# A change to a kernel

A Trainium2 kernel in raw Bass for eight cores. Each change is traced through the code before it is run; then its result is given, and at the end why.

## The inputs

From the reference program:

~~~python
kernel_name = 'mk_hybrid_d1_jaxref_r8_25d5ce'
~~~

The reference program's inputs, by name, type and shape, before any split over the cores:

~~~text
L0_attn_a_x: float32 [2, 1024, 128]
L0_attn_a_w_qkv: float32 [8, 16, 48]
L0_attn_a_w_proj: float32 [8, 16, 16]
L0_attn_a_b_proj: float32 [128]
L0_attn_b_ln1_g: float32 [128]
L0_attn_b_ln1_b: float32 [128]
L0_attn_b_w_qkv: float32 [128, 384]
L0_attn_b_b_qkv: float32 [384]
L0_attn_b_w_out: float32 [128, 128]
L0_attn_b_b_out: float32 [128]
L0_attn_b_ln2_g: float32 [128]
L0_attn_b_ln2_b: float32 [128]
L0_attn_b_w1: float32 [128, 512]
L0_attn_b_b1: float32 [512]
L0_attn_b_w2: float32 [512, 128]
L0_attn_b_b2: float32 [128]
L0_ffn_router_w: float32 [8, 128]
L0_ffn_w1: float32 [8, 512, 128]
L0_ffn_b1: float32 [8, 512]
L0_ffn_w2: float32 [8, 128, 512]
L0_ffn_b2: float32 [8, 128]
~~~

## The kernel

This version passes the check below. Parts that the changes do not touch are left out, as marked.

~~~python
from contextlib import ExitStack
import numpy as np
import concourse.bass as bass
from concourse import mybir
F32 = mybir.dt.float32
F32R = mybir.dt.float32r
BF16 = mybir.dt.bfloat16
ALU = mybir.AluOpType
ACT = mybir.ActivationFunctionType
AX = mybir.AxisListType.X
P = 128
B, N, CORES = 2, 1024, 8
OWN = B * N // CORES
BK = 64
TQ = OWN + BK
NT = N // P
H, D = 16, 8
SCALE = float(D) ** -0.5
EPS = 1e-5
PAIRS, QUADS = H // 2, H // 4
E, FF = 8, 512
LATE_EXPERTS = 2
FC = FF // P
WINDOWS = OWN // BK
K_PARTS = (0, 0, 0, 1, 1, 2)
Q_PARTS = (0, 1, 2, 0, 1, 0)
NR = len(K_PARTS)
PAIR_ROWS = 2 * D
STACK = NR * PAIR_ROWS
MAX_PARTS = 2
MAXROWS = slice(STACK, STACK + MAX_PARTS)
OWN_AT = BK
COLS0 = ((0, OWN_AT, P), (1, OWN_AT + P, P), (2, 0, BK))
COLS1 = ((0, 0, P), (1, P, P))
FIRST = dict(ident=P, wk0=STACK, wq0=2 * STACK)
SECOND = dict(wq=2 * P, wk=P, wv=P)
LATER = dict(wpa=P, bpa=P, rw=E, b1e=E * FC, colb=12, maskh=H, hm=2,
             wqkvb=3 * P, bvb=P, bob=P, b2b=P, wob=P, w1b=FF, w2b=FC * P)
HALVES = dict(identb=P, less=P, lessk=2 * STACK, lessq=2 * STACK, selk=3 * STACK, selq=3 * STACK, causal=P, tri=E * E)
SELECTS = dict(selk2=3 * STACK, selq2=3 * STACK, selk3=3 * STACK, selq3=3 * STACK)
LN1G, LN1B, LN2G, LN2B, BQ, BKC, B1C = 0, 1, 2, 3, 4, 5, 6
STEPS = NT
ON_CHIP = 4
THROUGH_DRAM = ((ON_CHIP, PAIRS),)
STACKS_IN = 16 * 6
MAX_AT = ((1, 4, 7, 11, 14), (2, 4, 8, 12, 14))
TURN_AT = (12, 11)
VALUES_AT = ((0, 5, 8, 12), (3, 6, 10, 11))
NORM_AT = 15
AHEAD_OF = ((1, 3), (1, 4), (2, 0), (2, 1), (2, 2))
FIRST_PAIR = {2: [("max", 1, 2)], 3: [("v", 0)], 4: [("max", 1, 3)], 6: [("max", 1, 4)], 8: [("v", 1)],
# ... lines 52 to 74 left out
AHEAD = [("max", 0, 0), ("max", 0, 1), ("all_k", 1), ("all_q",), ("less_k", 1, 0), ("less_k", 1, 1), ("max", 0, 2),
         ("less_q", 1), ("less_k", 2, 0), ("less_k", 2, 1), ("max", 0, 3), ("less_q", 2), ("max", 0, 4),
         ("stack",), ("turn", 0), ("max", 1, 0), ("max", 1, 1)]
MAIN = AHEAD + [x for p in range(PAIRS) for i in range(2 * STEPS) for x in extras(p, i)]
SLOTTED = [x for x in MAIN if x[0] in ("max", "turn", "norm", "kstack", "qstack")]
def slot_of(item):
    return SLOTTED.index(item) % 2
def max_number(p, c):
    return sum(x[0] == "max" for x in SLOTTED[:SLOTTED.index(("max", p, c)) + 1])
def offsets(sizes):
    at, found = 0, {}
    for name, n in sizes.items():
        found[name] = (at, at + n)
        at += n
    return found, at
def build(nc, dram, out):
    with ExitStack() as ctx:
        def sb(name, shape, dt=F32, stack=ctx):
            return stack.enter_context(nc.sbuf_tensor(name, shape, dt))
        sems = {}
        def S(name):
            if name not in sems:
                sems[name] = ctx.enter_context(nc.semaphore(name))
            return sems[name]
        def packed(name, sizes, dt):
            found, total = offsets(sizes)
            whole = sb(name, [P, total], dt)
            return whole, {k: whole[:, a:b] for k, (a, b) in found.items()}
# ... lines 103 to 110 left out
        wpa, bpa, rw, colb, maskh, hm = (c2[k] for k in ("wpa", "bpa", "rw", "colb", "maskh", "hm"))
# ... lines 112 to 117 left out
        SELK, SELQ = ({1: first_sel} | {p: c5[f"{name}{p}"].rearrange("p (s m) -> p s m", s=3) for p in range(2, ON_CHIP)}
# ... lines 119 to 122 left out
        X = sb("X", [P, NT, P])
        XN = sb("XN", [P, NT, P])
        HN = sb("HN", [P, 3, P])
# ... lines 126 to 136 left out
        XT = sb("XT", [P, N])
        WR = [sb(f"WR{j}", [P, 2, FF]) for j in range(2)]
        WH = sb("WH", [P, E, 2, FF], F32R)
        WL = sb("WL", [P, E, 2, FF], F32R)
        with ExitStack() as one:
            KA = sb("KA", [P, PAIRS, N], BF16, one)
            QZ = sb("QZ", [P, PAIRS, 2, TQ], BF16, one)
            QH = sb("QH", [P, PAIRS, 2, BK], BF16, one)
            Vs = sb("Vs", [P, NT, H, D + 1], F32, one)
            OT = sb("OT", [P, QUADS, TQ], F32, one)
# ... lines 147 to 153 left out
            EX = (even, odd)
            mx = sb("mx", [P, 2, 5], F32, one)
            mparts = sb("mparts", [P, 2, 5, MAX_PARTS], BF16, one)
        with ExitStack() as two:
            XH = sb("XH", [P, TQ], F32R, two)
            XL = sb("XL", [P, TQ], F32R, two)
            CB = sb("CB", [P, E, TQ], F32, two)
            L = sb("L", [P, 3, E], F32, two)
# ... lines 162 to 172 left out
            with ExitStack() as hidden:
                G = [sb(f"G{j}", [P, FC, TQ], F32, hidden) for j in range(2)]
                GH = [sb(f"GH{j}", [P, FC, TQ], F32R, hidden) for j in range(2)]
                GL = [sb(f"GL{j}", [P, FC, TQ], F32R, hidden) for j in range(2)]
            QF = sb("QF", [P, OWN], F32, two)
            QM = sb("QM", [P, WINDOWS, H, BK], F32, two)
            KT = sb("KT", [P, TQ], F32, two)
            Vb = sb("Vb", [P, WINDOWS, H, 32], F32, two)
            PB = [sb(f"PB{j}", [P, 4, P], F32, two) for j in range(4)]
            PT = [sb(f"PT{j}", [P, 4, P], F32, two) for j in range(4)]
# ... lines 183 to 185 left out
        ps = ctx.enter_context(nc.psum_tensor("ps", [P, 8, 512], F32))
        SB, OB, MB = (0, 1, 2), 3, (4, 6)
        LAST = (6, 5, 7)
        BACK = (0, 6, 3)
        UB, YB, CBB, TB = (0, 1, 2, 3), (4, 5, 6, 7), 6, 7
        REST = slice(ON_CHIP * PAIR_ROWS, P)
        kst = nc.dram_tensor("kst", (3, PAIR_ROWS, PAIRS - ON_CHIP, N), BF16, kind="Internal").ap()
        qst = nc.dram_tensor("qst", (3, PAIR_ROWS, PAIRS - ON_CHIP, 2 * TQ), BF16, kind="Internal").ap()
        block = ctx.enter_context(nc.Block())
        LATE_TURNS = 2 * WINDOWS - 2
        WITH_HALO, ALONE = ((0, P), (1, P), (2, BK)), ((0, P), (1, P))
        NORM_TILES = dict(na=tuple((t, P) for t in range(NT)), n0=WITH_HALO, nb=WITH_HALO,
# ... lines 198 to 202 left out
        def norm_moments(ve, tag, src, i):
            t, n = NORM_TILES[tag][i]
            nc.vector.bn_stats(st[0:n, t, :], src(t, n)).then_inc(S("norm_stats"), 1)
        def norm_aggregate(ve, tag, i):
            t, n = NORM_TILES[tag][i]
            ve.wait_ge(S("norm_stats"), norm_at[tag] + i + 1)
            nc.vector.bn_aggr(mv[0:n, t, :], st[0:n, t, :]).then_inc(S("norm_moments"), 1)
        def norm_apply(ve, tag, x, dst, i, rstd_count):
            t, n = NORM_TILES[tag][i]
            ve.wait_ge(S("norm_rstd"), rstd_count)
            nc.vector.tensor_scalar(dst[0:n, t, :], x[0:n, t, :], mv[0:n, t, 0:1], rstd[0:n, t:t + 1],
                                    ALU.subtract, ALU.mult).then_inc(S(f"{tag}_normed"), 1)
        def of_x(t, n):
            return X[0:n, t, :]
        SUMS = dict(n0=(2, 4, 1), nb=(0, 1, 2), nb2=(0, 1), n1=(4, 5))
        def sums(tag):
            return lambda t, n: ps[0:n, SUMS[tag][t], 0:P]
        def put_residual(tag, src, t, n):
            nc.tensor.matmul(sums(tag)(t, n), ident[0:n, 0:n], src[0:n, t, :], start=True, stop=False, skip_group_check=True)
        def copy_sums(act, tag, dst, done):
            for i, (t, n) in enumerate(NORM_TILES[tag]):
                act.wait_ge(S("norm_stats"), norm_at[tag] + i + 1)
                nc.scalar.activation(dst[0:n, t, :], sums(tag)(t, n), ACT.Copy).then_inc(S(done), 1)
        RSTD_AT = dict(na=0, n0=2, nb=3, nb2=5, n1=6)
        def norm_vector(ve, tag, x, dst, ready, copied):
            tiles = NORM_TILES[tag]
            for i in range(len(tiles)):
                ve.wait_ge(S(ready), i + 1)
                norm_moments(ve, tag, sums(tag), i)
            for i in range(len(tiles)):
                norm_aggregate(ve, tag, i)
            norm_guard(ve, 0, len(tiles), norm_at[tag] + len(tiles), rstd, 1.0, EPS)
            for i in range(len(tiles)):
                ve.wait_ge(S(copied), i + 1)
                norm_apply(ve, tag, x, dst, i, RSTD_AT[tag] + 1)
        def norm_guard(ve, lo, hi, moments, to, scale, eps):
            ve.wait_ge(S("norm_moments"), moments)
            nc.vector.tensor_scalar(to[:, lo:hi], mv[:, lo:hi, 1], scale, eps, ALU.mult, ALU.add).then_inc(S("norm_guarded"), 1)
        def norm_power(g, lo, hi, number, to):
            g.wait_ge(S("norm_guarded"), number)
            nc.gpsimd.tensor_tensor(to[:, lo:hi], to[:, lo:hi], mhalf[:, lo:hi], ALU.pow).then_inc(S("norm_rstd"), 1)
        def keep_warm(n, bank=5):
            for _ in range(n):
                nc.tensor.matmul(ps[:, bank, :], warmth[:, 0:P], warmth[:, :], start=True, stop=True)
        def turn(pe, src, cols, bank, normed):
            for i, (t, at, n) in enumerate(cols):
                pe.wait_ge(S(normed), i + 1)
                last = nc.tensor.transpose(ps[:, bank, at:at + n], src[0:n, t, :], ident[0:n, 0:n])
            return last
        ROUTE_APART = 10
        WEIGHED = {2: (), 3: (), 4: (0, 1), 5: (2, 3), 6: (4, 5), 7: ()}
        BIAS_AT = (1, 1)
        COMBINE_AT = (2, 0)
        def split_weights(ve, e, half):
            ve.wait_ge(S(f"w_in{e % 2}"), 16 * (e // 2 + 1))
            nc.vector.tensor_copy(WH[:, e, half, :], WR[e % 2][:, half, :]).then_inc(S("w_high_late"), 1)
            ve.wait_ge(S("w_high_late"), 2 * (e - E + LATE_EXPERTS) + half + 1)
            nc.vector.tensor_tensor(WL[:, e, half, :], WR[e % 2][:, half, :], WH[:, e, half, :], ALU.subtract)\
              .then_inc(S("w_low_late"), 1)
        class Mixture:
            def __init__(self, m, number, cols, residual, normed, warm):
                self.m, self.r, self.cols, self.residual, self.normed, self.warm = m, number, cols, residual, normed, warm
                self.n = sum(n for _, _, n in cols)
                self.e0 = E * number
            def sem(self, name):
                return S(f"{self.m}_{name}")
            def first_highs(self, e):
                return (E - 1) * self.r + max(e, 1)
            def tensor(self, pe):
                n, e0 = self.n, self.e0
                def up(e):
                    for f in range(FC):
                        w = slice(f * P, (f + 1) * P)
                        if e:
                            pe.wait_ge(S("gelu_out"), FC * (e0 + e - 1) + f + 1)
                        for k, (a, x) in enumerate(((WH, XH), (WL, XH), (WH, XL))):
                            if e == 0 and f == 0 and k == 2:
                                pe.wait_ge(self.sem("xl"), 1)
                            ins = nc.tensor.matmul(ps[:, UB[f], 0:n], a[:, e, 0, w], x[:, 0:n],
                                                   start=(k == 0), stop=(k == 2))
                        ins.then_inc(S("up_done"), 1)
                        if (e, f) == COMBINE_AT:
                            pe.wait_ge(self.sem("weights"), 1)
                            for t, at, k in self.cols:
                                last = nc.tensor.transpose(ps[0:E, TB, at:at + k], comb[0:k, t, :], ident[0:k, 0:k])
                            last.then_inc(self.sem("combT_full"), 1)
                def down(e):
                    if e >= len(YB):
                        pe.wait_ge(S("y_weighed"), e0 + e - len(YB) + 1)
                    if YB[e % len(YB)] == CBB:
                        pe.wait_ge(self.sem("acc0"), 1)
                    y = ps[:, YB[e % len(YB)], 0:n]
                    def product(f, a, g, k):
                        return nc.tensor.matmul(y, a[:, e, 1, f * P:(f + 1) * P], g[e % 2][:, f, 0:n],
                                                start=(f == 0 and k == 0), stop=(f == FC - 1 and k == 2))
                    for half in range(2):
# ... lines 299 to 302 left out
                        if half:
                            pe.wait_ge(S("g_high_second"), e0 + e + 1)
                        elif e == 1:
                            pe.wait_ge(self.sem("g_high_one"), 1)
# ... lines 307 to 309 left out
                        for f in chunks:
                            product(f, WH, GH, 0)
                            product(f, WL, GH, 1)
                        pe.wait_ge(S("g_low"), 2 * (e0 + e) + half + 1)
                        for f in chunks:
                            ins = product(f, WH, GL, 2)
                    ins.then_inc(S("down_done"), 1)
                pe.wait_ge(S(self.residual), len(self.cols))
                for t, at, k in self.cols:
                    last = nc.tensor.transpose(ps[:, YB[0], at:at + k], X[0:k, t, :], ident[0:k, 0:k])
                last.then_inc(S("residual_turned"), 1)
                keep_warm(*self.warm)
                for i, (t, at, k) in enumerate(self.cols):
                    pe.wait_ge(S(self.normed), i + 1)
                    for bank in (CBB, TB):
                        last = nc.tensor.transpose(ps[:, bank, at:at + k], XN[0:k, t, :], ident[0:k, 0:k])
                last.then_inc(self.sem("turned"), 1)
                keep_warm(2)
                pe.wait_ge(self.sem("xt"), 1)
                for t, at, k in self.cols:
                    last = nc.tensor.matmul(ps[0:k, CBB, t * E:(t + 1) * E], XT[:, at:at + k], rw, start=True, stop=True)
                last.then_inc(self.sem("logits"), 1)
                pe.wait_ge(S("w_low"), 4)
                pe.wait_ge(self.sem("xh"), 1)
                up(0)
                for e in range(1, E + 1):
                    if e < E:
                        if self.r == 0 and e < E - LATE_EXPERTS:
                            pe.wait_ge(S("w_low"), 4 * e + 4)
                        elif self.r == 0:
                            pe.wait_ge(S("w_low_late"), 2 * (e - E + LATE_EXPERTS) + 2)
                        up(e)
                    down(e - 1)
                pe.wait_ge(S("gelu_out"), FC * (e0 + E))
                pe.wait_ge(self.sem("acc"), E - 1)
                for t, at, k in self.cols:
                    nc.tensor.matmul(sums("nb")(t, k), acc[:, at:at + k], ident, start=True, stop=False, skip_group_check=True)
                pe.wait_ge(S("y_weighed"), e0 + E)
                for t, at, k in self.cols:
                    nc.tensor.matmul(sums("nb")(t, k), yw[(E - 1) % 2][:, at:at + k], ident, start=False, stop=True,
                                     skip_group_check=True).then_inc(self.sem("y_turned"), 1)
            def scalar(self, act):
# ... lines 352 to 354 left out
                act.wait_ge(self.sem("turned"), 1)
                nc.scalar.activation(XH[:, 0:n], ps[:, TB, 0:n], ACT.Copy).then_inc(self.sem("xh"), 1)
                def gelu(e, f):
                    act.wait_ge(S("up_done"), FC * (e0 + e) + f + 1)
                    if e >= 2 and f == 0:
                        act.wait_ge(S("g_low"), 2 * (e0 + e) - 2)
                    nc.scalar.activation(G[e % 2][:, f, 0:n], ps[:, UB[f], 0:n], ACT.Gelu,
                                         bias=b1e[:, e, f:f + 1]).then_inc(S("gelu_out"), 1)
                def high(e, half):
                    f = 2 * half
                    act.wait_ge(S("gelu_out"), FC * (e0 + e) + f + 2)
                    if e >= 2 or self.r:
                        act.wait_ge(S("down_done"), e0 + e - 1)
                    nc.scalar.activation(GH[e % 2][:, f:f + 2, 0:n], G[e % 2][:, f:f + 2, 0:n], ACT.Copy)\
                      .then_inc(S("g_high_second") if half else self.sem("g_high_one"), 1)
# ... lines 370 to 378 left out
            def vector(self, ve):
                n, e0 = self.n, self.e0
                ve.wait_ge(self.sem("turned"), 1)
                nc.vector.tensor_copy(XT[:, 0:n], ps[:, CBB, 0:n]).then_inc(self.sem("xt"), 1)
                ve.wait_ge(self.sem("xt"), 1)
                ve.wait_ge(self.sem("xh"), 1)
                nc.vector.tensor_tensor(XL[:, 0:n], XT[:, 0:n], XH[:, 0:n], ALU.subtract).then_inc(self.sem("xl"), 1)
                def high(e):
                    if e >= 2:
                        ve.wait_ge(S("down_done"), e0 + e - 1)
                    ve.wait_ge(S("gelu_out"), FC * (e0 + e) + 2)
                    nc.vector.tensor_copy(GH[e % 2][:, 0:2, 0:n], G[e % 2][:, 0:2, 0:n]).then_inc(S("g_high_first"), 1)
                def low(e, half):
                    f = slice(2 * half, 2 * half + 2)
                    if e >= 2:
                        ve.wait_ge(S("down_done"), e0 + e - 1)
                    if half:
                        ve.wait_ge(S("g_high_second"), e0 + e + 1)
                    elif e == 1:
                        ve.wait_ge(self.sem("g_high_one"), 1)
                    else:
                        ve.wait_ge(S("g_high_first"), self.first_highs(e))
                    nc.vector.tensor_tensor(GL[e % 2][:, f, 0:n], G[e % 2][:, f, 0:n], GH[e % 2][:, f, 0:n], ALU.subtract)\
                      .then_inc(S("g_low"), 1)
                def weigh(e):
                    ve.wait_ge(S("down_done"), e0 + e + 1)
                    ve.wait_ge(self.sem("cb_in"), 16)
                    if e >= 2:
                        ve.wait_ge(self.sem("acc"), e - 1)
                    nc.vector.tensor_tensor(yw[e % 2][:, 0:n], ps[:, YB[e % len(YB)], 0:n], CB[:, e, 0:n], ALU.mult)\
                      .then_inc(S("y_weighed"), 1)
                self.route(ve, (lambda: high(0), lambda: low(0, 0)), lambda: low(0, 1))
                low(1, 0)
                low(1, 1)
                for e in range(2, E):
                    high(e)
                    low(e, 0)
                    if e == E - 1:
                        weigh(E - 2)
                    low(e, 1)
                    if e == 2:
                        ve.wait_ge(self.sem("bias_full"), 1)
                        ve.wait_ge(self.sem("xh"), 1)
                        nc.vector.tensor_tensor(acc[:, 0:n], acc[:, 0:n], ps[:, CBB, 0:n], ALU.add).then_inc(self.sem("acc0"), 1)
                    if self.r == 0 and e in (2, 3):
                        split_weights(ve, E - 1, e - 2)
# ... lines 425 to 427 left out
            def route(self, ve, first_half, second_half):
                done = self.sem("route")
                count = [0]
                def step(ins):
                    count[0] += 1
                    ins.then_inc(done, 1)
                    return count[0]
                nt = len(self.cols)
                ve.wait_ge(S("l_clear"), 1)
                ve.wait_ge(self.sem("logits"), 1)
                for t, _, k in self.cols:
                    ins = nc.vector.tensor_copy(L[0:k, t, :], ps[0:k, CBB, t * E:(t + 1) * E])
                filled = step(ins)
                l, tie, beat = L[:, 0:nt, :], ties[:, 0:nt], beats[:, 0:nt]
                mine = l.unsqueeze(3).broadcast_to([P, nt, E, E])
                theirs = l.unsqueeze(2).broadcast_to([P, nt, E, E])
                ve.wait_ge(done, filled)
                tied = step(nc.vector.tensor_tensor(tie, theirs, mine, ALU.is_equal))
                highest = step(nc.vector.tensor_reduce(lmax[:, 0:nt], l, AX, ALU.max))
                beaten = step(nc.vector.tensor_tensor(beat, theirs, mine, ALU.is_gt))
                ve.wait_ge(done, tied)
                lower = step(nc.vector.tensor_tensor(tie, tie, tri.unsqueeze(1).broadcast_to([P, nt, E, E]), ALU.mult))
                ve.wait_ge(done, highest)
                step(nc.vector.tensor_tensor(cres[:, 0:nt, :], l,
                                             lmax[:, 0:nt].unsqueeze(2).broadcast_to([P, nt, E]), ALU.subtract))
                ve.wait_ge(done, lower)
                beaten = step(nc.vector.tensor_tensor(beat, beat, tie, ALU.add))
                first_half[0]()
                ve.wait_ge(done, beaten)
                ranked = step(nc.vector.tensor_reduce(rank[:, 0:nt, :], beat, AX, ALU.add))
                first_half[1]()
                r, c = rank[:, 0:nt, :], comb[:, 0:nt, :]
                ve.wait_ge(done, ranked)
                chosen = step(nc.vector.scalar_tensor_tensor(c, r, 1.0, cres[:, 0:nt, :], ALU.is_equal, ALU.mult))
                ve.wait_ge(done, chosen)
                apart_at = step(nc.vector.tensor_reduce(apart[:, 0:nt], c, AX, ALU.add))
                assert apart_at == ROUTE_APART
                second_half()
                ratio = ratios[:, 0:nt]
                ve.wait_ge(self.sem("exps"), 1)
                total = step(nc.vector.tensor_scalar(lmax[:, 0:nt], ratio, 1.0, None, ALU.add))
                second = step(nc.vector.scalar_tensor_tensor(c, r, 1.0, ratio.unsqueeze(2).broadcast_to([P, nt, E]),
                                                             ALU.is_equal, ALU.mult))
                ve.wait_ge(done, total)
                inverse = step(nc.vector.reciprocal(lmax[:, 0:nt], lmax[:, 0:nt]))
                ve.wait_ge(done, second)
                both = step(nc.vector.scalar_tensor_tensor(c, r, 0.0, c, ALU.is_equal, ALU.add))
                ve.wait_ge(done, inverse)
                ve.wait_ge(done, both)
                nc.vector.tensor_tensor(c, c, lmax[:, 0:nt].unsqueeze(2).broadcast_to([P, nt, E]), ALU.mult)\
                  .then_inc(self.sem("weights"), 1)
            def sync(self, sp):
                combs = nc.dram_tensor(f"{self.m}_combs", (E, self.n), F32, kind="Internal").ap()
                sp.wait_ge(self.sem("combT"), 1)
                sp.dma_start(combs, combT[:, 0:self.n]).then_inc(self.sem("combs_out"), 16)
                sp.wait_ge(self.sem("combs_out"), 16)
                sp.dma_start(CB[:, :, 0:self.n], combs.unsqueeze(0).broadcast_to([P, E, self.n])).then_inc(self.sem("cb_in"), 16)
            def gpsimd(self, g):
                n, nt = self.n, len(self.cols)
                g.wait_ge(self.sem("route"), ROUTE_APART)
                nc.gpsimd.tensor_tensor(ratios[:, 0:nt], euler[:, 0:nt], apart[:, 0:nt], ALU.pow)\
                  .then_inc(self.sem("exps"), 1)
                g.wait_ge(self.sem("acc0"), 1)
                for e in range(E - 1):
                    g.wait_ge(S("y_weighed"), self.e0 + e + 1)
                    if e:
                        g.wait_ge(self.sem("acc"), e)
                    nc.gpsimd.tensor_tensor(acc[:, 0:n], acc[:, 0:n], yw[e % 2][:, 0:n], ALU.add).then_inc(self.sem("acc"), 1)
        mix0 = Mixture("m0", 0, COLS0, "x1", "n0_normed", (3, 5))
        mix1 = Mixture("m1", 1, COLS1, "x3", "n1_normed", (4, 6))
        @block.sync
        def _(sp):
            for i in range(2):
                sp.dma_start(X[:, 4 * i:4 * i + 4, :], dram["x"].rearrange("(t p) c -> p t c", p=P)[:, 4 * i:4 * i + 4, :])\
                  .then_inc(S(f"x_in{i}"), 16)
            sp.dma_start(first[:, :], dram["first"]).then_inc(S("first_in"), 16)
            sp.dma_start(second[:, :], dram["second"]).then_inc(S("second_in"), 16)
            sp.dma_start(halves[:, :], dram["halves"]).then_inc(S("halves_in"), 16)
            sp.dma_start(selects[:, :], dram["selects"]).then_inc(S("selects_in"), 16)
            sp.dma_start(KA[MAXROWS, :, :].rearrange("r a t -> r (a t)"), dram["ones"]).then_inc(S("ones_in"), 16)
            for part in range(3):
                for i in range(2):
                    sp.wait_ge(S(f"k_copied{i}"), part + 1)
                sp.dma_start(kst[part].rearrange("q a t -> a q t"), partk[REST, part, :]).then_inc(S("kst_out"), 16)
                sp.wait_ge(S("q_copied"), part + 1)
                sp.dma_start(qst[part].rearrange("q a n -> a q n"), partq[REST, part, :, :].rearrange("p j t -> p (j t)"))\
                  .then_inc(S("qst_out"), 16)
            sp.wait_ge(S("kst_out"), 3 * 16)
            sp.wait_ge(S("qst_out"), 3 * 16)
            for a, b in THROUGH_DRAM:
                row = 0
                for part, groups in ((0, 3), (1, 2), (2, 1)):
                    rows = PAIR_ROWS * groups
                    sp.dma_start(KA[row:row + rows, a:b, :].rearrange("r a t -> r (a t)"),
                                 kst[part, :, a - ON_CHIP:b - ON_CHIP, :].rearrange("q a t -> q (a t)").unsqueeze(0)
                                 .broadcast_to([groups, PAIR_ROWS, (b - a) * N])).then_inc(S(f"stacks_in{a}"), 16)
                    row += rows
                row = 0
                for parts in (3, 2, 1):
# ... lines 527 to 530 left out
                    row += rows
            sp.wait_ge(S("stacks_in4"), STACKS_IN)
            sp.dma_start(later[:, :], dram["later"]).then_inc(S("later_in"), 16)
            sp.dma_start(b2[:, :], dram["b2"]).then_inc(S("small_in"), 16)
            for e in range(E):
                if e >= 2:
                    sp.wait_ge(S("w_low"), 4 * (e - 1))
                sp.dma_start(WR[e % 2][:, :, :], dram["ffn_w"][e]).then_inc(S(f"w_in{e % 2}"), 16)
            mix0.sync(sp)
            mix1.sync(sp)
            for t in range(2):
                sp.wait_ge(S("m1_x"), t + 1)
                sp.dma_start(out[t * P:(t + 1) * P, :], X[:, t, :]).then_inc(S("stored"), 16)
            sp.wait_ge(S("stored"), 2 * 16)
        @block.gpsimd
        def _(g):
# ... lines 547 to 552 left out
            def split_weights(e):
                g.wait_ge(S(f"w_in{e % 2}"), 16 * (e // 2 + 1))
                for i in range(4):
                    c = (slice(None), i // 2, slice(256 * (i % 2), 256 * (i % 2) + 256))
                    wh, wl, raw = WH[:, e][c], WL[:, e][c], WR[e % 2][c]
                    nc.gpsimd.tensor_copy(wh, raw).then_inc(S("w_high"), 1)
                    g.wait_ge(S("w_high"), 4 * e + i + 1)
                    nc.gpsimd.tensor_tensor(wl, raw, wh, ALU.subtract).then_inc(S("w_low"), 1)
# ... lines 561 to 578 left out
            for w, h in ((1, slice(8, H)), (2, slice(0, H)), (3, slice(0, H))):
                nh = h.stop - h.start
                nc.gpsimd.tensor_tensor(QM[:, w, h, :], QF[:, w * BK:(w + 1) * BK].unsqueeze(1).broadcast_to([P, nh, BK]),
                                        maskh[:, h].unsqueeze(2).broadcast_to([P, nh, BK]), ALU.mult).then_inc(S("qm_late"), 1)
            g.wait_ge(S("hbv_set"), 1)
            g.wait_ge(S("vb_scaled"), 2)
            for w0, w1, bias in ((0, 1, hbv), (1, WINDOWS, bvb)):
                v = Vb[:, w0:w1, :, 0:D]
                nc.gpsimd.tensor_tensor(v, v, bias.rearrange("p (h d) -> p h d", h=H).unsqueeze(1)
                                        .broadcast_to([P, w1 - w0, H, D]), ALU.add).then_inc(S("vb_out"), 1)
            g.wait_ge(S("m0_x"), 2)
            g.wait_ge(S("norm_rstd"), RSTD_AT["nb"] + 2)
# ... lines 591 to 605 left out
        def _(act):
# ... lines 607 to 610 left out
            act.wait_ge(S("na_turned"), 1)
            nc.scalar.activation(XT[:, 0:512], ps[:, 0, :], ACT.Copy).then_inc(S("xt_first"), 1)
            for stage in range(3):
                for i in range(2):
# ... lines 615 to 618 left out
            def k_part(stage, i, ready):
                act.wait_ge(S("k_ready"), ready)
                nc.scalar.activation(partk[:, stage, 512 * i:512 * i + 512], ps[:, i, :], ACT.Copy).then_inc(S(f"k_copied{i}"), 1)
            def q_part(stage):
                act.wait_ge(S("q_ready"), stage + 1)
                nc.scalar.activation(partq[:, stage, :, :], ps[:, 2:4, 0:TQ], ACT.Copy).then_inc(S("q_copied"), 1)
# ... lines 625 to 635 left out
            def stack_out(p):
                bank = MB[slot_of(("kstack", p))]
                act.wait_ge(S("k_stacked"), p)
                nc.scalar.activation(KA[0:STACK, p, :], ps[0:STACK, bank:bank + 2, :].rearrange("p a n -> p (a n)"), ACT.Copy)\
                  .then_inc(S("ka_out"), 1)
            def v_out(i):
                act.wait_ge(S("vs_set"), 1)
                act.wait_ge(S("a_v"), i + 1)
                nc.scalar.activation(Vs[:, 4 * i:4 * i + 4, :, 0:D].rearrange("p m h d -> p (m h) d"),
                                     ps[:, OB, :].rearrange("p (m d) -> p m d", d=D), ACT.Copy).then_inc(S("v_out"), 1)
            def turned(p):
                bank = MB[slot_of(("turn", p))]
                act.wait_ge(S("turned"), p + 1)
                nc.scalar.activation(QZ[MAXROWS, p, :, OWN_AT:TQ],
                                     ps[MAXROWS, bank, :].rearrange("p (j n) -> p j n", j=2), ACT.Copy)
                nc.scalar.activation(QZ[MAXROWS, p, :, 0:BK],
                                     ps[MAXROWS, bank + 1, 0:P].rearrange("p (j n) -> p j n", j=2), ACT.Copy)\
                  .then_inc(S("turn_out"), 1)
            def values_out(q):
                act.wait_ge(S("pv_done"), STEPS * (q + 1))
                nc.scalar.activation(OT[:, q, :], ps[:, OB, 0:TQ], ACT.Copy).then_inc(S("o_out"), 1)
# ... lines 657 to 682 left out
            for t, at, n in COLS0:
                act.wait_ge(S("o_back"), t + 1)
                nc.scalar.activation(XT[:, at:at + n], ps[:, BACK[t], 0:n], ACT.Copy).then_inc(S("o_xt"), 1)
            nc.scalar.activation(warm[:, :], mhalf[:, 0:1], ACT.Gelu)
            copy_sums(act, "n0", X, "x1")
# ... lines 688 to 701 left out
            def b_exp(u):
                act.wait_ge(S("b_shifted"), u + 1)
                nc.scalar.activation(PB[u % 4][:, :, :], PB[u % 4][:, :, :], ACT.Exp).then_inc(S("b_exp"), 1)
            def b_pt(u):
                act.wait_ge(S("b_pturned"), u + 1)
                if u >= 4:
                    act.wait_ge(S("b_pv"), u - 3)
                nc.scalar.activation(PT[u % 4][:, :, :], ps[:, 4 + u % 2, :].rearrange("p (a n) -> p a n", a=4),
                                     ACT.Copy).then_inc(S("b_pt"), 1)
            def b_xt(t):
                act.wait_ge(S("ob_back"), t + 1)
                nc.scalar.activation(XT[:, t * P:(t + 1) * P], ps[:, 2 + t, 0:P], ACT.Copy).then_inc(S("ob_xt"), 1)
            def b_out(u):
                act.wait_ge(S("b_pv"), u + 1)
                w, i = u // 2, u % 2
                at = BK * (w % 2)
                nc.scalar.activation(OTb[:, w // 2, 2 * i:2 * i + 2, at:at + BK],
                                     ps[:, 6 + i, 0:2 * BK].rearrange("p (q n) -> p q n", q=2),
                                     ACT.Copy).then_inc(S("ob_out"), 1)
# ... lines 721 to 753 left out
        def _(ve):
# ... lines 755 to 768 left out
            ve.wait_ge(S("na_turned"), 2)
            nc.vector.tensor_copy(XT[:, 512:1024], ps[:, 1, :]).then_inc(S("xt_second"), 1)
            for stage in range(3):
                for j in range(2):
# ... lines 773 to 775 left out
            def gather_halo(a, b):
                nc.vector.tensor_copy(QH[0:STACK, a:b, :, :], QZ[0:STACK, a:b, :, 0:BK]).then_inc(S("qh_out"), 1)
# ... lines 778 to 781 left out
            def split_max(p):
                m, parts, done = mx[:, p % 2, :], mparts[:, p % 2], S("max_split")
                ve.wait_ge(S("max_done"), max_number(p, 4))
                if p >= 2:
                    ve.wait_ge(S("turned"), p - 1)
                nc.vector.tensor_copy(parts[:, :, 0], m).then_inc(done, 1)
                ve.wait_ge(done, MAX_PARTS * p + 1)
                nc.vector.tensor_tensor(parts[:, :, 1], m, parts[:, :, 0], ALU.subtract).then_inc(done, 1)
            def head_norm(q, bank):
# ... lines 791 to 795 left out
                for i, (t0, t1, n) in enumerate(((0, 2, P), (2, 3, BK))):
# ... lines 797 to 799 left out
                    nc.vector.tensor_tensor(
                        HN[0:n, t0:t1, 32 * q:32 * q + 32].rearrange("p t (h d) -> p t h d", h=4), o[:, :, :, 0:D],
                        r.unsqueeze(3).broadcast_to([n, t1 - t0, 4, D]), ALU.mult).then_inc(S("o_normed"), 1)
            seen = 0
            for item in SLOTTED:
# ... lines 805 to 837 left out
            for t, _, n in COLS0:
                ve.wait_ge(S("rs_ready"), 2 * QUADS - 1 + t)
                nc.vector.tensor_tensor(
                    HN[0:n, t, P - 32:P].rearrange("p (h d) -> p h d", h=4),
                    ps[0:n, LAST[t], 0:P].rearrange("p (h c) -> p h c", h=4)[:, :, 0:D],
                    rs[0:n, t, 4 * QUADS - 4:4 * QUADS].unsqueeze(2).broadcast_to([n, 4, D]), ALU.mult).then_inc(S("o_normed"), 1)
            norm_vector(ve, "n0", X, XN, "a_projected", "x1")
            mix0.vector(ve)
# ... lines 846 to 858 left out
            def spread(w, i):
                h = slice(8 * i, 8 * i + 8)
                q = ps[:, 3, w * BK:(w + 1) * BK].unsqueeze(1).broadcast_to([P, 8, BK])
                nc.vector.scalar_tensor_tensor(QM[:, w, h, :], q, colb[:, BQ:BQ + 1], maskh[:, h].unsqueeze(2).broadcast_to([P, 8, BK]),
                                               ALU.add, ALU.mult).then_inc(S("qm_early"), 1)
            def scores_of(u):
                return ps[:, u % 4, :].rearrange("p (a n) -> p a n", n=P)
            def b_max(u):
                ve.wait_ge(S("b_scored"), u + 1)
                nc.vector.tensor_reduce(mxb[:, u % 4, :], scores_of(u), AX, ALU.max).then_inc(S("b_max"), 1)
            def b_shift(u):
                ve.wait_ge(S("b_max"), u + 1)
                if u >= 4:
                    ve.wait_ge(S("b_pturned"), u - 3)
                nc.vector.tensor_tensor(PB[u % 4][:, :, :], scores_of(u),
                                        mxb[:, u % 4, :].unsqueeze(2).broadcast_to([P, 4, P]),
                                        ALU.subtract).then_inc(S("b_shifted"), 1)
# ... lines 876 to 878 left out
            def b_norm(t):
                ve.wait_ge(S("ob_turned"), t + 1)
                o = ps[:, t, :].rearrange("p (h c) -> p h c", h=H)
                nc.vector.reciprocal(rs[:, t, :], o[:, :, D]).then_inc(S("b_inverse"), 1)
                ve.wait_ge(S("b_inverse"), t + 1)
                nc.vector.tensor_tensor(HN[:, t, :].rearrange("p (h d) -> p h d", h=H), o[:, :, 0:D],
                                        rs[:, t, :].unsqueeze(2).broadcast_to([P, H, D]), ALU.mult).then_inc(S("ob_normed"), 1)
            def b_pt(u):
                ve.wait_ge(S("b_pturned"), u + 1)
                ve.wait_ge(S("b_pv"), u - 3)
                nc.vector.tensor_copy(PT[u % 4][:, :, :], ps[:, 4 + u % 2, :].rearrange("p (a n) -> p a n", a=4))\
                  .then_inc(S("b_pt_late"), 1)
# ... lines 891 to 900 left out
        def _(pe):
# ... lines 902 to 915 left out
            def first_of_k(i):
                pe.wait_ge(S(("xt_first", "xt_second")[i]), 1)
                nc.tensor.matmul(ps[0:STACK, 2 + i, :], wk0, XT[:, 512 * i:512 * i + 512], start=True, stop=True)\
                  .then_inc(S("k0_ready"), 1)
            def first_of_q(j):
                pe.wait_ge(S("wq0_scaled"), 1)
                nc.tensor.matmul(ps[0:STACK, 4 + j, 0:TQ], wq0[:, j, :], XT[:, 0:TQ], start=True, stop=True).then_inc(S("q0_ready"), 1)
            def less_k0(stage, i):
                pe.wait_ge(S("k0_copied"), 2 * (stage - 1) + i + 1)
                nc.tensor.matmul(ps[0:STACK, 2 + i, :], lessk[0:STACK, stage - 1, :],
                                 first_k[0:STACK, stage - 1, 512 * i:512 * i + 512],
                                 start=False, stop=True, skip_group_check=True).then_inc(S("k0_ready"), 1)
            def less_q0(stage, j):
                pe.wait_ge(S("q0_copied"), 2 * (stage - 1) + j + 1)
                nc.tensor.matmul(ps[0:STACK, 4 + j, 0:TQ], lessq[0:STACK, stage - 1, :], first_q[0:STACK, stage - 1, j, :],
                                 start=False, stop=True, skip_group_check=True).then_inc(S("q0_ready"), 1)
# ... lines 932 to 944 left out
            def do_all_k(i):
                nc.tensor.matmul(ps[:, i, :], wk, XT[:, 512 * i:512 * i + 512], start=True, stop=True).then_inc(S("k_ready"), 1)
            def do_all_q():
                pe.wait_ge(S("wq_scaled"), 1)
                pe.wait_ge(S("k0_copied"), 6)
                for j in range(2):
                    last = nc.tensor.matmul(ps[:, 2 + j, 0:TQ], wq[:, j * P:(j + 1) * P], XT[:, 0:TQ], start=True, stop=True)
                last.then_inc(S("q_ready"), 1)
            def do_less_k(stage, i):
                pe.wait_ge(S(f"k_copied{i}"), stage)
                nc.tensor.matmul(ps[:, i, :], less, partk[:, stage - 1, 512 * i:512 * i + 512],
                                 start=False, stop=True, skip_group_check=True).then_inc(S("k_ready"), 1)
            def do_less_q(stage):
                pe.wait_ge(S("q_copied"), stage)
                for j in range(2):
                    last = nc.tensor.matmul(ps[:, 2 + j, 0:TQ], less, partq[:, stage - 1, j, :],
                                            start=False, stop=True, skip_group_check=True)
                last.then_inc(S("q_ready"), 1)
# ... lines 963 to 975 left out
            def do_v(i):
                if i:
                    pe.wait_ge(S("v_out"), 1)
                for t in range(4):
                    m = 4 * i + t
                    last = nc.tensor.matmul(ps[:, OB, t * P:(t + 1) * P], XT[:, m * P:(m + 1) * P], wv, start=True, stop=True)
                last.then_inc(S("a_v"), 1)
# ... lines 983 to 1020 left out
            def do_turn(p):
                bank = MB[slot_of(("turn", p))]
                slot_free(("turn", p))
                pe.wait_ge(S("max_split"), MAX_PARTS * (p + 1))
                for c in range(5):
                    o = ps[MAXROWS, bank, c * P:(c + 1) * P] if c < 4 else ps[MAXROWS, bank + 1, 0:P]
                    last = nc.tensor.matmul(o, mparts[:, p % 2, c, :], identb, start=True, stop=True)
                last.then_inc(S("turned"), 1)
            def do_norm(q):
                bank = MB[slot_of(("norm", q))]
                slot_free(("norm", q))
                pe.wait_ge(S("o_out"), q + 1)
                for t, at, n in COLS0:
                    last = nc.tensor.transpose(ps[0:n, bank, t * P:(t + 1) * P], OT[:, q, at:at + n], ident)
                last.then_inc(S("o_turned"), 1)
            def do_pv(q, k):
                pe.wait_ge(S("exp_done"), 2 * STEPS * (2 * q + 1) + 2 * k + 2)
                if q == 0 and k == 0:
                    pe.wait_ge(S("v_out"), 2)
                if k == 0 and q:
                    pe.wait_ge(S("o_out"), q)
                for h in range(4):
                    last = nc.tensor.matmul(ps[32 * h:32 * h + D + 1, OB, 0:TQ], Vs[:, k, 4 * q + h, :],
                                            EX[h // 2][:, k, h % 2, :], start=(k == 0), stop=(k == STEPS - 1))
                last.then_inc(S("pv_done"), 1)
            def do_kstack(p):
                bank = MB[slot_of(("kstack", p))]
                slot_free(("kstack", p))
                pe.wait_ge(S("selects_in"), 16)
                for i in range(2):
                    for s in range(3):
                        last = nc.tensor.matmul(ps[0:STACK, bank + i, :], SELK[p][:, s, :], partk[:, s, 512 * i:512 * i + 512],
                                                start=(s == 0), stop=(s == 2))
                last.then_inc(S("k_stacked"), 1)
            def do_qstack(p):
                bank = MB[slot_of(("qstack", p))]
                slot_free(("qstack", p))
                pe.wait_ge(S("selects_in"), 16)
                for j in range(2):
                    for s in range(3):
                        last = nc.tensor.matmul(ps[0:STACK, bank + j, 0:TQ], SELQ[p][:, s, :], partq[:, s, j, :],
                                                start=(s == 0), stop=(s == 2))
                last.then_inc(S("q_stacked"), 1)
            DO = dict(kstack=do_kstack, qstack=do_qstack, max=do_max, turn=do_turn, norm=do_norm, pv=do_pv, less_k=do_less_k, less_q=do_less_q,
# ... lines 1065 to 1105 left out
            pe.wait_ge(S("b_xt"), 1)
            nc.tensor.matmul(ps[:, 1, 0:P], wqkvb[:, P:2 * P], XT[:, 0:P], start=True, stop=True).then_inc(S("b_k"), 1)
            nc.tensor.matmul(ps[:, 3, 0:OWN], wqkvb[:, 0:P], XT[:, BK:TQ], start=True, stop=True).then_inc(S("b_q"), 1)
            nc.tensor.matmul(ps[:, 4, P:TQ], wqkvb[:, P:2 * P], XT[:, P:TQ], start=True, stop=True).then_inc(S("b_k"), 1)
            nc.tensor.matmul(ps[:, 5, 0:OWN], wqkvb[:, 0:P], XT[:, BK:TQ], start=True, stop=True).then_inc(S("b_q"), 1)
            def b_all_values():
                for w in range(WINDOWS):
                    last = nc.tensor.matmul(ps[:, 6, w * P:(w + 1) * P], XT[:, w * BK:w * BK + P], wqkvb[:, 2 * P:3 * P],
                                            start=True, stop=True)
                last.then_inc(S("b_v"), 1)
# ... lines 1116 to 1132 left out
            def b_turn(u):
                pe.wait_ge(S("b_exp"), u + 1)
                if u >= 2:
                    pe.wait_ge(S("b_pt"), u - 1)
                for a in range(4):
                    last = nc.tensor.transpose(ps[:, 4 + u % 2, a * P:(a + 1) * P], PB[u % 4][:, a, :], ident)
                last.then_inc(S("b_pturned"), 1)
# ... lines 1140 to 1154 left out
            def b_heads(t):
                pe.wait_ge(S("b_shifted"), 5 + t)
                for q in range(QUADS):
                    if q % 2 == 0:
                        pe.wait_ge(S("ob_out"), 4 * t + 3 + q // 2)
                    last = nc.tensor.transpose(ps[:, t, q * P:(q + 1) * P], OTb[:, t, q, :], ident)
                last.then_inc(S("ob_turned"), 1)
            def b_back(t):
                pe.wait_ge(S("ob_normed"), t + 1)
                nc.tensor.transpose(ps[:, 2 + t, 0:P], HN[:, t, :], ident).then_inc(S("ob_back"), 1)
                if t == 0:
                    pe.wait_ge(S("xn_biased"), 1)
                put_residual("nb2", XN, t, P)
            def b_project(t):
                pe.wait_ge(S("ob_xt"), t + 1)
                nc.tensor.matmul(sums("nb2")(t, P), XT[:, t * P:(t + 1) * P], wob, start=False, stop=True, skip_group_check=True)\
                  .then_inc(S("b_projected"), 1)
# ... lines 1172 to 1193 left out
            for f in range(FC):
                nc.tensor.matmul(ps[:, f, 0:OWN], w1b[:, f * P:(f + 1) * P], XT[:, 0:OWN], start=True, stop=True).then_inc(S("mlp_up"), 1)
            pe.wait_ge(S("x_plus"), 1)
            for t, n in ALONE:
                put_residual("n1", X, t, n)
            for f in range(FC):
                pe.wait_ge(S("mlp_gelu"), f + 1)
                for t in range(2):
                    ins = nc.tensor.matmul(sums("n1")(t, P), Gb[:, f, t * P:(t + 1) * P], w2b[:, f, :],
                                           start=False, stop=(f == FC - 1), skip_group_check=True)
                    if f == FC - 1:
                        ins.then_inc(S("mlp_down"), 1)
            keep_warm(3, 6)
            mix1.tensor(pe)
def kernel(**inputs):
# ... lines 1209 to 1213 left out
    def blockdiag(w):
        g, ci, co = w.shape
        full = np.zeros((g * ci, g * co), f32)
        for k in range(g):
            full[k * ci:(k + 1) * ci, k * co:(k + 1) * co] = w[k]
        return full
    def rows(v):
        return np.broadcast_to(v, (P, v.shape[0]))
    def selector(parts, pair=1):
        full = np.zeros((P, 3, STACK), f32)
        for r, part in enumerate(parts):
            for i in range(PAIR_ROWS):
                full[PAIR_ROWS * pair + i, part, PAIR_ROWS * r + i] = 1
        return full.reshape(P, -1)
    def taking_off(parts):
        full = np.zeros((P, 2, STACK), f32)
        for r, part in enumerate(parts):
            for i in range(PAIR_ROWS * r, PAIR_ROWS * (r + 1)):
                full[i, :part, i] = -1
        return full.reshape(P, -1)
# ... lines 1234 to 1244 left out
    cols = [a["L0_attn_b_ln1_g"], a["L0_attn_b_ln1_b"], a["L0_attn_b_ln2_g"], a["L0_attn_b_ln2_b"],
            bq[0:P], bq[P:2 * P]] + [a["L0_attn_b_b1"][f * P:(f + 1) * P] for f in range(FC)]
    cols += [np.zeros(P, f32)] * (12 - len(cols))
    def pack(sizes, parts, dt):
        for name, n in sizes.items():
            assert parts[name].shape == (P, n), (name, parts[name].shape)
        return np.ascontiguousarray(np.concatenate([parts[k] for k in sizes], axis=1).astype(dt) if dt is bf16
                                    else np.concatenate([parts[k] for k in sizes], axis=1))
# ... lines 1253 to 1259 left out
    shared = {
        "first": pack(FIRST, dict(ident=np.eye(P, dtype=f32), wk0=np.tile(wqkv[:, P:P + PAIR_ROWS], (1, NR)),
                                  wq0=np.tile(wq[:, :, 0].reshape(P, 2, PAIR_ROWS), (1, 1, NR)).reshape(P, 2 * STACK)), f32),
# ... lines 1263 to 1288 left out
    dram = {k[3:]: nc.dram_tensor(k, v.shape, mybir.dt.from_np(v.dtype), kind="ExternalInput").ap()
            for k, v in in_maps[0].items()}
    out = nc.dram_tensor("out", (OWN, P), F32, kind="ExternalOutput").ap()
# ... lines 1292 to 1295 left out
~~~

## The check

Each version is built for the chip and then run in the instruction-level simulator with its race detector on. The run must end, and the outputs must be finite and agree with the reference within bounds. A version can fail by a data race, a semaphore race, a deadlock, NaN or inf, wrong values, a read of memory that it has not written, or a refusal by the build. The simulator fills memory that was never written with NaN and refuses most reads of bytes that still belong to an earlier tile. The race detector takes semaphore waits and drains, with what follows from them, as order. Queue order serves between TensorE's matmuls and transposes, except in the row-tile case below; on another engine it does not order a compute instruction's write after an earlier compute instruction's read, whatever the distance. It also counts as data races, when nothing orders them, two engines on one PSUM bank and 32-partition quadrant, reads included; two matmuls from different row tiles of one tiling mode into one bank and quadrant; and two Pool instructions in which different Q7 cores both read or both write the same 16 partitions, the cores being counted from each operand's start partition. A wait on an engine's compute instruction covers its earlier compute instructions. Most reads of SBUF or PSUM bytes last written under another tensor's name are refused, padding included.

## Change 1, to the kernel above

~~~diff
--- before.py
+++ after.py
@@ -252,7 +252,7 @@
         ROUTE_APART = 10
         WEIGHED = {2: (), 3: (), 4: (0, 1), 5: (2, 3), 6: (4, 5), 7: ()}
         BIAS_AT = (1, 1)
-        COMBINE_AT = (2, 0)
+        COMBINE_AT = (2, 3)
         def split_weights(ve, e, half):
             ve.wait_ge(S(f"w_in{e % 2}"), 16 * (e // 2 + 1))
             nc.vector.tensor_copy(WH[:, e, half, :], WR[e % 2][:, half, :]).then_inc(S("w_high_late"), 1)
@@ -270,16 +270,29 @@
                 return (E - 1) * self.r + max(e, 1)
             def tensor(self, pe):
                 n, e0 = self.n, self.e0
+                def up_product(e, f, k):
+                    a, x = ((WH, XH), (WL, XH), (WH, XL))[k]
+                    return nc.tensor.matmul(ps[:, UB[f], 0:n], a[:, e, 0, f * P:(f + 1) * P], x[:, 0:n],
+                                            start=(k == 0), stop=(k == 2))
+                def first_up():
+                    for f in range(2):
+                        up_product(0, f, 0)
+                        up_product(0, f, 1)
+                    pe.wait_ge(self.sem("xl"), 1)
+                    for f in range(2):
+                        up_product(0, f, 2).then_inc(S("up_done"), 1)
+                    for t, at, k in self.cols:
+                        last = nc.tensor.matmul(ps[0:k, CBB, t * E:(t + 1) * E], XT[:, at:at + k], rw, start=True, stop=True)
+                    last.then_inc(self.sem("logits"), 1)
+                    for f in range(2, FC):
+                        for k in range(3):
+                            ins = up_product(0, f, k)
+                        ins.then_inc(S("up_done"), 1)
                 def up(e):
                     for f in range(FC):
-                        w = slice(f * P, (f + 1) * P)
-                        if e:
-                            pe.wait_ge(S("gelu_out"), FC * (e0 + e - 1) + f + 1)
-                        for k, (a, x) in enumerate(((WH, XH), (WL, XH), (WH, XL))):
-                            if e == 0 and f == 0 and k == 2:
-                                pe.wait_ge(self.sem("xl"), 1)
-                            ins = nc.tensor.matmul(ps[:, UB[f], 0:n], a[:, e, 0, w], x[:, 0:n],
-                                                   start=(k == 0), stop=(k == 2))
+                        pe.wait_ge(S("gelu_out"), FC * (e0 + e - 1) + f + 1)
+                        for k in range(3):
+                            ins = up_product(e, f, k)
                         ins.then_inc(S("up_done"), 1)
                         if (e, f) == COMBINE_AT:
                             pe.wait_ge(self.sem("weights"), 1)
@@ -325,13 +338,10 @@
                         last = nc.tensor.transpose(ps[:, bank, at:at + k], XN[0:k, t, :], ident[0:k, 0:k])
                 last.then_inc(self.sem("turned"), 1)
                 keep_warm(2)
-                pe.wait_ge(self.sem("xt"), 1)
-                for t, at, k in self.cols:
-                    last = nc.tensor.matmul(ps[0:k, CBB, t * E:(t + 1) * E], XT[:, at:at + k], rw, start=True, stop=True)
-                last.then_inc(self.sem("logits"), 1)
                 pe.wait_ge(S("w_low"), 4)
                 pe.wait_ge(self.sem("xh"), 1)
-                up(0)
+                pe.wait_ge(self.sem("xt"), 1)
+                first_up()
                 for e in range(1, E + 1):
                     if e < E:
                         if self.r == 0 and e < E - LATE_EXPERTS:
@@ -402,7 +412,7 @@
                       .then_inc(S("g_low"), 1)
                 def weigh(e):
                     ve.wait_ge(S("down_done"), e0 + e + 1)
-                    ve.wait_ge(self.sem("cb_in"), 16)
+                    ve.wait_ge(self.sem(f"cb_in{e // (E // 2)}"), 16)
                     if e >= 2:
                         ve.wait_ge(self.sem("acc"), e - 1)
                     nc.vector.tensor_tensor(yw[e % 2][:, 0:n], ps[:, YB[e % len(YB)], 0:n], CB[:, e, 0:n], ALU.mult)\
@@ -444,6 +454,7 @@
                 ve.wait_ge(done, filled)
                 tied = step(nc.vector.tensor_tensor(tie, theirs, mine, ALU.is_equal))
                 highest = step(nc.vector.tensor_reduce(lmax[:, 0:nt], l, AX, ALU.max))
+                first_half[0]()
                 beaten = step(nc.vector.tensor_tensor(beat, theirs, mine, ALU.is_gt))
                 ve.wait_ge(done, tied)
                 lower = step(nc.vector.tensor_tensor(tie, tie, tri.unsqueeze(1).broadcast_to([P, nt, E, E]), ALU.mult))
@@ -452,17 +463,16 @@
                                              lmax[:, 0:nt].unsqueeze(2).broadcast_to([P, nt, E]), ALU.subtract))
                 ve.wait_ge(done, lower)
                 beaten = step(nc.vector.tensor_tensor(beat, beat, tie, ALU.add))
-                first_half[0]()
+                first_half[1]()
                 ve.wait_ge(done, beaten)
                 ranked = step(nc.vector.tensor_reduce(rank[:, 0:nt, :], beat, AX, ALU.add))
-                first_half[1]()
+                second_half()
                 r, c = rank[:, 0:nt, :], comb[:, 0:nt, :]
                 ve.wait_ge(done, ranked)
                 chosen = step(nc.vector.scalar_tensor_tensor(c, r, 1.0, cres[:, 0:nt, :], ALU.is_equal, ALU.mult))
                 ve.wait_ge(done, chosen)
                 apart_at = step(nc.vector.tensor_reduce(apart[:, 0:nt], c, AX, ALU.add))
                 assert apart_at == ROUTE_APART
-                second_half()
                 ratio = ratios[:, 0:nt]
                 ve.wait_ge(self.sem("exps"), 1)
                 total = step(nc.vector.tensor_scalar(lmax[:, 0:nt], ratio, 1.0, None, ALU.add))
@@ -481,7 +491,10 @@
                 sp.wait_ge(self.sem("combT"), 1)
                 sp.dma_start(combs, combT[:, 0:self.n]).then_inc(self.sem("combs_out"), 16)
                 sp.wait_ge(self.sem("combs_out"), 16)
-                sp.dma_start(CB[:, :, 0:self.n], combs.unsqueeze(0).broadcast_to([P, E, self.n])).then_inc(self.sem("cb_in"), 16)
+                for i in range(2):
+                    some = slice(E // 2 * i, E // 2 * (i + 1))
+                    sp.dma_start(CB[:, some, 0:self.n], combs[some].unsqueeze(0).broadcast_to([P, E // 2, self.n]))\
+                      .then_inc(self.sem(f"cb_in{i}"), 16)
             def gpsimd(self, g):
                 n, nt = self.n, len(self.cols)
                 g.wait_ge(self.sem("route"), ROUTE_APART)
~~~

### Trace

1. The diff, hunk by hunk.
 - `COMBINE_AT` moves from (2, 0) to (2, 3). This is the place in `up` where `comb` is transposed into bank TB = 7.
 - `up_product` and `first_up` replace `up(0)`. They touch banks 0 to 3, bank CBB = 6, `XT`, `XH`, `XL`, and the semaphores `xl`, `up_done` and `logits`. `up` now waits on `gelu_out` unconditionally.
 - The logits block leaves its place before `w_low`/`xh`, and the `xt` wait goes after them.
 - `weigh` waits on `cb_in0` or `cb_in1`.
 - In `route`, `first_half[0]`, `first_half[1]` and `second_half` each move earlier.
 - The `CB` load becomes two DMAs of four experts each.

2. `first_up`, banks and flags. Issue order is f=0 (k=0,1), f=1 (k=0,1), then k=2 for f=0 and f=1. The groups for banks 0 and 1 are open together. The Trainium skill's PSUM page says `first_mm` clears bits only in the bank that holds the output, so bank 1's start leaves bank 0's partial sum alone. Each bank gets one start, at k=0. Banks 2 and 3 then run k=0,1,2 plainly, and the logits matmuls write bank 6 only.

3. `first_up`, operands. The first matmuls read `WH[:,0]` and `WL[:,0]` after `w_low` ≥ 4, and `XH` after `xh` ≥ 1. `XL` is first read at k=2, after `xl` ≥ 1. `XT` and bank 6 are covered by `pe.wait_ge(self.sem("xt"), 1)`. Could bank 6 still be read when logits are written? Its reader is the `tensor_copy` into `XT`, which increments `xt`. Bank 7's reader increments `xh`. Both waits precede `first_up`.

4. `up_done` counts. f=0 and f=1 make 1 and 2, then f=2 and f=3 make 3 and 4 (33 to 36 for mix1). `gelu(0, f)` waits for `FC * e0 + f + 1`, so each value means the same bank as before. In `up(1)`, f=0 waits for `gelu_out` ≥ 1 and f=3 for ≥ 4; `up` is only called with e from 1 to 7, so dropping `if e` changes nothing.

5. Does moving logits later make a cycle? `xl` comes from the Vector engine after `xt` and `xh`, all ahead of `route`. PE therefore gets through its `xl` wait before Vector waits on `logits`. Bank 0 to 3 readers from earlier phases include those of the n0 sums: these sit in banks 2, 4, 1, read by `bn_stats` and `copy_sums`; PE has waited on `n0_normed` and on `x1` for every tile. For mix1, PE waits on every `mlp_gelu` before `mix1.tensor`.

6. `route` counts: filled 1, tied 2, highest 3, first `beaten` 4, lower 5, `cres` 6, second `beaten` 7, ranked 8, chosen 9, apart 10. The three callbacks call no `step`, so `assert apart_at == ROUTE_APART` holds. The in-place add on `beat` waits for lower = 5, which covers step 4. `ranked` waits for 7, `chosen` for 8 (covering `cres` at 6), apart for 9.

7. Callbacks. `high(0)` waits for `gelu_out` ≥ 2 (34 in mix1). Those need `up_done` 2, given before logits, so the wait can be met. `low(0, 0)` waits for `first_highs(0)`: 1 in mix0; 8 in mix1, where mix0 issued seven highs (e=0, 2..7) and this is the eighth. `low(0, 1)` waits for `g_high_second` ≥ 1 (9 in mix1), whose source needs `gelu_out` 4, hence banks 2 and 3. PE issues those after logits without waiting on the route. Act's order is partly left out, yet `down(0)` precedes `up(2)` on PE and needs this high, so it cannot stand behind the combine copy in the passing version. Closed.

8. Overwriting `GH[0]` and `GL[0]` in mix1 earlier: `route` has waited on mix1's `logits`, a PE instruction after mix0's last `down`; a wait covers earlier PE work. `GL` counts still come in order (0,0), (0,1), (1,0), (1,1), as PE's `2 * (e0 + e) + half + 1` expects.

9. Later reuse of route buffers. After `apart` (10), `total` overwrites `lmax`, and `second` overwrites `c`. Both sit behind `exps`, which GpSimd gives only after `route` ≥ 10, so the reads of `lmax` and `c` are finished.

10. Combine at (2, 3). PE runs `first_up`, `up(1)`, `down(0)`, `up(2)`, then waits for `weights`. Vector reaches `weights` using only logits, e=0 gelus, `g_high_second` and `exps`; none of these needs `up(2)`. Bank 7 between (2,0) and (2,3) has no other user, since `up` writes 0 to 3. `down(1)`, where `BIAS_AT` presumably falls, still follows `up(2)`, and bank 6's logits copies are covered by `weights`. `down(2)` waits for `acc0`, and bank 7's next product is `down(3)`.

11. Act's copy to `combT` is in left-out lines. Could it sit ahead of a gelu that `up(2, 3)` needs? That gelu is (1, 3). `up(2, 3)` needs no e=2 gelu, so a copy at or after gelu (2, 0), or one keyed on `COMBINE_AT`, does not block. A copy ahead of (1, 3) is not shown and is not assumed.

12. Row tiles: the 64-row transposes of `comb[0:64]` all start at row 0, and PE queue order serves between them and the full matmuls.

13. `CB` halves: `some` is 0:4 then 4:8; `combs[some]` is [4, n], broadcast to [128, 4, n], equal to `CB[:, some, 0:n]`. Both follow `combs_out` ≥ 16. `weigh` uses `e // 4`: e=0..3 waits on `cb_in0`, e=4..7 on `cb_in1`. Each semaphore has one DMA, so 16 means that half has landed, as the Trainium skill's DMA page requires. Mix1's load follows mix1's `combT`, which follows PE's waits on mix0's `y_weighed` up to 8. One more semaphore per mixture is used; the total cannot be formed, and the growth is two.

14. Does anything printed still wait for plain `cb_in`? `weigh` was the only such line, and it changed with the load.

15. Forecast: no fault follows from the printed lines. The riskiest move is logits behind the first two up-groups with `high(0)` inside the route; `up_done` reaching 2 before logits, and the `xt` wait, close it. The remaining risk is Act's unseen position for the combine copy.

Verdict before the run: it passes the check (chance of passing: 87 in 100).

### Result

The version passed the check. It also gave the right result on a Trainium2 chip.

## Why change 1 passed

A near version failed with a semaphore race:

~~~text
SemaphoreRace: DVE (I-1339) waits for semaphore $120 m0_cb_in >= 16, which can be met by SP (I-102) (incremented it to 16) and also by SP (I-103) (incremented it to 32): on hardware the wait may pass after either.
~~~

From that version to this one:

~~~diff
--- before.py
+++ after.py
@@ -413,5 +413,5 @@
                 def weigh(e):
                     ve.wait_ge(S("down_done"), e0 + e + 1)
-                    ve.wait_ge(self.sem("cb_in"), 16 * (1 + e // (E // 2)))
+                    ve.wait_ge(self.sem(f"cb_in{e // (E // 2)}"), 16)
                     if e >= 2:
                         ve.wait_ge(self.sem("acc"), e - 1)
@@ -492,6 +492,8 @@
                 sp.dma_start(combs, combT[:, 0:self.n]).then_inc(self.sem("combs_out"), 16)
                 sp.wait_ge(self.sem("combs_out"), 16)
-                for some in (slice(0, E // 2), slice(E // 2, E)):
-                    sp.dma_start(CB[:, some, 0:self.n], combs[some].unsqueeze(0).broadcast_to([P, E // 2, self.n]))                      .then_inc(self.sem("cb_in"), 16)
+                for i in range(2):
+                    some = slice(E // 2 * i, E // 2 * (i + 1))
+                    sp.dma_start(CB[:, some, 0:self.n], combs[some].unsqueeze(0).broadcast_to([P, E // 2, self.n]))\
+                      .then_inc(self.sem(f"cb_in{i}"), 16)
             def gpsimd(self, g):
                 n, nt = self.n, len(self.cols)
~~~

The place most easily broken is the split `CB` load. Two `dma_start` calls are issued back to back after `sp.wait_ge(self.sem("combs_out"), 16)`, with no wait between them, so their completions are unordered. `weigh` keeps this right with `ve.wait_ge(self.sem(f"cb_in{e // (E // 2)}"), 16)`: each half has its own semaphore with a single increment of 16, so 16 can only mean that half has landed.

The near version put both increments on `cb_in` and waited for `16 * (1 + e // (E // 2))`. Its message says the Vector wait for `m0_cb_in >= 16` can be met by I-102 or by I-103. The rule comes from that message and from the Trainium skill's DMA page: two DMAs in flight on one semaphore can fill each other's count, so a wait that counts only one of them needs that transfer on its own semaphore. Experts 0 to 3 could then have been weighed from a half not fully landed.

The other real risk is logits issued behind the first two up-groups while `high(0)` sits inside `route`. It holds because `up_done` reaches 2 before logits, and `pe.wait_ge(self.sem("xt"), 1)` precedes `first_up`, after the bank 6 read.

The trace in hindsight. The forecast was right. Step 13 decided it: one DMA per semaphore, `e // 4` choosing the half. Steps 2 to 7 closed the reordering with recounted values: `up_done` 1 to 4 and 33 to 36, route steps 1 to 10, `first_highs(0)` 1 and 8.

Step 10 has the PE order right: `FC` is 4, so with `COMBINE_AT` at (2, 3) the wait for `weights` stands after f=3, the last group of `up(2)`, and its `up_done` increment. Its "using only" is too narrow, because `route` also waits for `l_clear` at its start. The change leaves that wait where it was, so the conclusion is unaffected.

Steps 7, 10 and 11 rested on left-out lines for Act's order, the place where `BIAS_AT` falls ("presumably") and the `combT` copy ("is not assumed"). The passing run settles that these make no deadlock in the simulator, and the chip run gave the right result.

To carry over. When one DMA load is split into several issued without a wait between them, check that each part that is waited for before the others has its own completion semaphore, and that every consumer is behind a wait, its own or another engine's that its own waits follow from, on the one for the part it reads, or for the full count of all the parts that share a semaphore.
